# A change to a kernel

A Trainium2 kernel in Tile for eight cores. Each change is traced through the code before it is run; then its result is given, and at the end why.

## The inputs

From the reference program:

~~~python
kernel_name = 'mk_recurrent_d1_jaxref_r4_9406a7'
_drawn_inputs = setup_float32
def setup_float32(seed: int=0):
    np.random.seed(seed)
    _w = jnp.asarray
    def _L0_attn_setup():
        import jax, jax.numpy as jnp
        import numpy as np
        import math
        EMBED_DIM = 256
        NUM_HEADS = 16
        HEAD_DIM = EMBED_DIM // NUM_HEADS
        key = jax.random.key(0)
        ks = jax.random.split(key, 5)
        B, S, D = (2, 512, EMBED_DIM)
        s = 1.0 / math.sqrt(D)
        x = jax.random.normal(ks[0], (B, S, D), dtype=jnp.float32)
        W_qkv = jax.random.normal(ks[1], (3 * D, D), dtype=jnp.float32) * s
        b_qkv = jax.random.normal(ks[2], (3 * D,), dtype=jnp.float32) * 0.01
        W_out = jax.random.normal(ks[3], (D, D), dtype=jnp.float32) * s
        b_out = jax.random.normal(ks[4], (D,), dtype=jnp.float32) * 0.01
        return {'x': x, 'W_qkv': W_qkv, 'b_qkv': b_qkv, 'W_out': W_out, 'b_out': b_out}
    _L0_attn_in = _L0_attn_setup()
    def _L0_ffn_setup():
        import jax, jax.numpy as jnp
        import numpy as np
        B, S, H = (2, 1024, 256)
        I = 128
        E = 8
        TOPK = 2
        NGROUP = 2
        TOPK_GROUP = 1
        ROUTED_SCALE = 1.0
        def _silu(x):
            return x * jax.nn.sigmoid(x)
        key = jax.random.key(0)
        ks = jax.random.split(key, 9)
        def w(k, shape, s=0.05):
            return jax.random.normal(k, shape, dtype=jnp.float32) * s
        return {'hidden_states': jax.random.normal(ks[0], (B, S, H), dtype=jnp.float32), 'router_weight': w(ks[1], (E, H)), 'correction_bias': w(ks[2], (E,)), 'w_gate': w(ks[3], (E, H, I)), 'w_up': w(ks[4], (E, H, I)), 'w_down': w(ks[5], (E, I, H)), 'sw_gate': w(ks[6], (H, I)), 'sw_up': w(ks[7], (H, I)), 'sw_down': w(ks[8], (I, H))}
    _L0_ffn_in = _L0_ffn_setup()
    _d = {'L0_attn_x': _L0_attn_in['x'], 'L0_attn_W_qkv': _L0_attn_in['W_qkv'], 'L0_attn_b_qkv': _L0_attn_in['b_qkv'], 'L0_attn_W_out': _L0_attn_in['W_out'], 'L0_attn_b_out': _L0_attn_in['b_out'], 'L0_ffn_router_weight': _L0_ffn_in['router_weight'], 'L0_ffn_correction_bias': _L0_ffn_in['correction_bias'], 'L0_ffn_w_gate': _L0_ffn_in['w_gate'], 'L0_ffn_w_up': _L0_ffn_in['w_up'], 'L0_ffn_w_down': _L0_ffn_in['w_down'], 'L0_ffn_sw_gate': _L0_ffn_in['sw_gate'], 'L0_ffn_sw_up': _L0_ffn_in['sw_up'], 'L0_ffn_sw_down': _L0_ffn_in['sw_down']}
    _x0 = _d['L0_attn_x']
    _d['L0_attn_x'] = jax.random.normal(jax.random.fold_in(jax.random.key(0), 1), (4, 2048, 256), dtype=_x0.dtype)
    del _x0
    return _d
def setup_float32(seed=0):
    import zlib
    import numpy as np
    out = dict(_drawn_inputs(seed))
    spreads = {}
    factors = {'L0_attn_b_qkv': 35.608,
     'L0_attn_b_out': 44.359,
     'L0_ffn_correction_bias': 14.972,
     'L0_ffn_router_weight': 3.602}
    for name, (base, spread) in spreads.items():
        noise = np.random.default_rng([zlib.crc32(name.encode()), seed]).standard_normal(out[name].shape)
        drawn = base * np.exp(spread * noise) if base else spread * noise
        out[name] = jnp.asarray(drawn.astype(out[name].dtype))
    for name, factor in factors.items():
        out[name] = (out[name] * factor).astype(out[name].dtype)
    return out
def setup_inputs():
    return {k: jnp.asarray(v).astype(jnp.bfloat16) for k, v in setup_float32(0).items()}
~~~

## The kernel

This version passes the check below. Parts that the changes do not touch are left out, as marked.

~~~python
import math
import ml_dtypes
import numpy as np
import concourse.bass as bass
import concourse.tile as tile
from concourse import mybir
F32 = mybir.dt.float32
BF = mybir.dt.bfloat16
ALU = mybir.AluOpType
AF = mybir.ActivationFunctionType
ENG = mybir.EngineType
NH = 16
# ... lines 13 to 16 left out
def _consts():
# ... lines 18 to 20 left out
    for half in range(2):
        vp = l if half == 0 else (l // 128) * 128 + 127 - (l % 128)
        pos[half, 0] = 1.0
        pos[half, 1] = vp & ~7
        pos[half, 2] = vp & 7
        pos[half, 3] = 1.0
    aug = np.zeros((3, 2, 4, 4, 32), np.float32)
    slopes = 2.0 ** (-np.arange(NH) / 2.0)
    for h in range(NH):
        g, hh = divmod(h, 4)
# ... lines 31 to 33 left out
        q, k = aug[:, 0, g, hh], aug[:, 1, g, hh]
# ... lines 35 to 44 left out
    em = np.exp(-slopes[None, :, None] * dmat[:, None, :])
    ident = np.eye(128)
    sel = np.zeros((128, 128))
    for hh in range(4):
        sel[32 * hh + 16, 32 * hh : 32 * hh + 32] = 1.0
    vec = np.zeros((128, 2), np.float32)
    r = p % 32
    vec[:, 0] = np.where((r >= 16) & (r < 24), -1.0, 1.0)
    vec[:, 1] = np.where((r >= 16) & (r < 24), 0.0, 1.0)
# ... lines 54 to 61 stand in the diff
    out = []
    for kt in range(16):
        lo, hi = max(q0, 128 * kt - w), min(q1, 128 * kt + 128 + w)
        if lo >= hi:
            continue
        d0, d1 = 128 * kt, 128 * kt + 128
        for a, b, v in ((lo, min(hi, d0), 1), (max(lo, d0), min(hi, d1), 2), (max(lo, d1), hi, 0)):
            if a < b:
# ... lines 70 to 93 stand in the diff
    tot = [len(p) for p in per]
    idx = [0] * 4
# ... lines 96 to 102 stand in the diff
    items = []
    for i in range(0, n, 3):
# ... lines 105 to 112 stand in the diff
    pos_d = nc.inline_tensor(pos_np, name="pos_rows")
    aug_d = nc.inline_tensor(aug_np, name="aug_rows")
    em_d = nc.inline_tensor(em_np, name="diag_decay")
    misc_d = nc.inline_tensor(misc_np, name="ident_sel")
# ... lines 117 to 119 left out
    x_in = ins["L0_attn_x"]
    out = outs[0]
    v = nc.vector
    with tc.sbuf_pool(name="const", bufs=1) as cp, tc.sbuf_pool(name="work", bufs=1) as wp, \
            tc.psum_pool(name="ps", bufs=1) as pp, \
            tc.manual_schedule(engines={ENG.PE, ENG.Activation, ENG.DVE, ENG.SP}):
        T = lambda pool, shape, dt, name, **kw: pool.tile(shape, dt, name=name, **kw)
        W = lambda shape, dt, tag, bufs=2: wp.tile(shape, dt, name=tag, tag=tag, bufs=bufs)
        xs = [T(cp, [128, 4, 256], BF, f"x{i}") for i in range(4)]
        misc = T(cp, [128, 2, 128], BF, "misc")
        ident = misc[:, 0, :]
        sel4 = misc[:, 1, :].rearrange("p (h m) -> p h m", m=32)[:, :, 0]
        wn = W([128, 3, 512], BF, "P", 5)[:].rearrange("p a (b k) -> p (a b) k", b=2)
        posr = T(cp, [128, 2048], BF, "posr")
        augt = T(cp, [128, 2, 4, 128], BF, "augt")
        vec = T(cp, [128, 2], F32, "vec")
        bvb = T(cp, [128, 256], BF, "bvb")
        em = T(cp, [128, 16, 128], BF, "em")
        rw = T(cp, [8, 256], BF, "rw")
        cb = T(cp, [128, 8], BF, "cb")
        wo = T(cp, [128, 2, 256], BF, "wo")
        bob = T(cp, [128, 256], BF, "bob")
        wg = T(cp, [128, 9, 2, 128], BF, "wg")
        wu = T(cp, [128, 9, 2, 128], BF, "wu")
        wd = T(cp, [128, 9, 256], BF, "wd")
        wqk = T(cp, [128, 2, 2, 4, 4, 32], BF, "wqk")
        wv = T(cp, [128, 2, 256], BF, "wv")
        wop = T(cp, [128, 2, 4, 4, 32], BF, "wop")
        woT = T(cp, [128, 4, 256], BF, "woT")
        xnT = [T(cp, [128, 2, 512], BF, f"xnT{i}") for i in range(4)]
        xT = {}
        KT = [[T(cp, [128, 512], BF, f"KT{g}_{t}") for t in range(4)] for g in range(4)]
        QT = [[T(cp, [128, 3, 512], BF, f"QT{g}_{c}") for c in range(2)] for g in range(4)]
        V = [T(cp, [128, 4, 16, 18], BF, f"V{t}") for t in range(4)]
        gate = T(cp, [128, 8, 256], BF, "gate")
        xb = T(cp, [128, 8, 256], BF, "xb")
        hT = {}
# ... lines 157 to 163 stand in the diff
        acc = pp.tile([128, 512], F32, name="acc")
        h_sp = nc.sync.partition_id() % 2
        h_act = nc.scalar.partition_id() % 2
        h_dve = v.partition_id() % 2
# ... lines 168 to 178 stand in the diff
        nc.gpsimd.memset(mhalf[:], -0.5)
        nc.sync.dma_start(out=posr[0:4, 0:512], in_=pos_d[bass.ds(h_sp, 1), :, 0:512].rearrange("a r l -> (a r) l"))
        nc.gpsimd.dma_start(out=augt[0:3, :, :, :].rearrange("p a g m -> p (a g m)"), in_=aug_d[:, :])
        bq = ins["L0_attn_b_qkv"]
# ... lines 183 to 187 left out
        nc.scalar.dma_start(out=em[:, 12:16, :], in_=em_d[:, 1536:2048].rearrange("p (h i) -> p h i", h=4))
        nc.sync.dma_start(out=wn[:, 4:6, :], in_=ins["L0_attn_W_qkv"][512:768, :].rearrange("(r p) k -> p r k", p=128))
        nc.sync.dma_start(out=bvb[:], in_=bq[512:768].rearrange("(o d) -> o d", o=1).to_broadcast([128, 256]))
# ... lines 191 to 198 left out
        nc.sync.dma_start(out=em[:, 0:12, :], in_=em_d[:, 0:1536].rearrange("p (h i) -> p h i", h=12))
        nc.sync.dma_start(out=rw[:], in_=ins["L0_ffn_router_weight"][:, :])
        nc.sync.dma_start(out=cb[:], in_=ins["L0_ffn_correction_bias"][:].rearrange("(o e) -> o e", o=1).to_broadcast([128, 8]))
        for dst, big, small in ((wg, "w_gate", "sw_gate"), (wu, "w_up", "sw_up")):
            for k in range(2):
                nc.sync.dma_start(out=dst[:, 0:8, k, :], in_=ins["L0_ffn_" + big][:, 128 * k : 128 * k + 128, :].rearrange("e p i -> p e i"))
            nc.sync.dma_start(out=dst[:, 8, :, :], in_=ins["L0_ffn_" + small][:, :].rearrange("(k p) i -> p k i", p=128))
        nc.sync.dma_start(out=wd[:, 0:8, :], in_=ins["L0_ffn_w_down"][:, :, :].rearrange("e p h -> p e h"))
        nc.sync.dma_start(out=wd[:, 8, :], in_=ins["L0_ffn_sw_down"][:, :])
        nc.sync.dma_start(out=wo[:], in_=ins["L0_attn_W_out"][:, :].rearrange("(r p) k -> p r k", p=128))
        nc.sync.dma_start(out=bob[:], in_=ins["L0_attn_b_out"][:].rearrange("(o d) -> o d", o=1).to_broadcast([128, 256]))
# ... lines 210 to 213 left out
        def ps_s(name="S"):
            return pp.tile([128, 3, 512], F32, name=name, tag="S", bufs=2)
        state = {"tail": False, "t": 0}
        def ps_m(name="m", dt=F32):
            if state["tail"]:
                return ps_s(name)[:, 0, :]
            return pp.tile([128, 512 if dt == F32 else 1024], dt, name=name, tag="m", bufs=1)[:]
        post = {}
        def later(n, fn):
            post.setdefault(state["t"] + n, []).append(fn)
        xns = {}
        def ln_a(tb):
            st = W([128, 4, 6], F32, "st")
            for j in range(4):
                v.bn_stats(st[:, j, :], xs[tb][:, j, :])
            for j in range(4):
                v.bn_aggr(stat[:, 4 * tb + j, :], st[:, j, :])
            blk = stat[:, 4 * tb : 4 * tb + 4, 1:2]
            v.tensor_scalar(blk, blk, 1e-5, None, ALU.add)
            nc.gpsimd.tensor_tensor(blk, blk, mhalf[:], ALU.pow)
        def ln_b(tb):
            xn = xns[tb] = W([128, 4, 256], BF, "xn", 3)
            for j in range(4):
                v.tensor_scalar(xn[:, j, :], xs[tb][:, j, :], stat[:, 4 * tb + j, 0:1],
                                stat[:, 4 * tb + j, 1:2], ALU.subtract, ALU.mult)
        def transpose_block(src, dst):
            pt = ps_m("pt", BF)
            pv = pt.rearrange("p (k j t) -> p k j t", k=2, j=4)
            for j in range(4):
                for k in range(2):
                    nc.tensor.transpose(pv[:, k, j, :], src[:, j, 128 * k : 128 * k + 128], ident)
            v.tensor_copy(dst if isinstance(dst, bass.AP) else dst[:], pv.rearrange("p k j t -> p k (j t)"))
        def transpose_raw(i):
            xT[i] = W([128, 4, 256], BF, "xn", 3)[:].rearrange("p a b -> p (a b)").rearrange("p (k n) -> p k n", k=2)
            transpose_block(xs[i], xT[i])
        def proj(a, g, tb, dst_ps):
            for k in range(2):
                nc.tensor.matmul(dst_ps, wqk[:, a, k, g, :, :].rearrange("p h m -> p (h m)"), xnT[tb][:, k, :],
                                 start=(k == 0), stop=False)
            nc.tensor.matmul(dst_ps, augt[:, a, g, :], posr[:, 512 * tb : 512 * tb + 512], start=False, stop=True)
        def proj_k(g, tb):
            ps = ps_m("pk")
            proj(1, g, tb, ps)
            v.tensor_copy(KT[g][tb][:], ps)
        def q_versions(q):
            v.tensor_scalar(q[:, 2, :], q[:, 0, :], vec[:, 1:2], None, ALU.mult)
            v.tensor_scalar(q[:, 1, :], q[:, 0, :], vec[:, 0:1], None, ALU.mult)
        def proj_q(g, c):
            ps = ps_m("pq")
            proj(0, g, c, ps)
            v.tensor_copy(QT[g][c][:, 0, :], ps)
            q_versions(QT[g][c])
        def proj_v(tb, jj, ps=None):
            ps = ps_m("pv") if ps is None else ps
            for j in (2 * jj, 2 * jj + 1):
                o = 256 * (j % 2)
                for k in range(2):
                    nc.tensor.matmul(ps[:, o : o + 256], xnT[tb][:, k, 128 * j : 128 * j + 128], wv[:, k, :],
                                     start=(k == 0), stop=(k == 1))
            v.tensor_tensor(
                V[tb][:, 2 * jj : 2 * jj + 2, :, 0:16], ps.rearrange("p (j h d) -> p j h d", j=2, h=16),
                bvb[:].rearrange("p (j h d) -> p j h d", j=1, h=16).to_broadcast([128, 2, 16, 16]), ALU.add)
        def prep_wo():
            pt = ps_m("pwo", BF)
# ... lines 278 to 282 left out
        R = lambda n: T(cp, [128, 8, 8], F32, n)
        B8 = lambda ap: ap.to_broadcast([128, 8, 8])
        raw = T(cp, [128, 72], F32, "rt_raw")
        t0, sc, sf, mk, oh, oh2, wt = (R(f"rt{i}") for i in range(7))
        S1 = lambda n: T(cp, [128, 16, 1], F32, n)
        pA, pB, pC, pD, gs = (S1(f"rg{i}") for i in range(5))
        gm = T(cp, [128, 8, 2], F32, "rt_gm")
# ... lines 290 to 295 stand in the diff
                nc.tensor.transpose(pt[:, 8 * k : 8 * k + 8], rw[:, 128 * k : 128 * k + 128], ident[0:8, 0:8])
            v.tensor_copy(rwT[:].rearrange("p k e -> p (k e)"), pt[:, 0:16])
        def router_b():
            lg = ps_m("plg")
# ... lines 300 to 306 left out
            mean8 = stat[:, 0:8, 0:1]
            rstd8 = stat[:, 0:8, 1:2]
            wsum = raw[:, 64:72].rearrange("p (o e) -> p o e", o=1).to_broadcast([128, 8, 8])
            v.tensor_tensor(t0[:], B8(mean8), wsum, ALU.mult)
# ... lines 311 to 360 stand in the diff
            v.tensor_copy(combT[:], pt2[0:64, 0:128])
            nc.sync.dma_start(out=comb_d[:, :], in_=combT[:])
            nc.sync.dma_start(out=cbb[:].rearrange("p t e l -> p (t e l)"),
                              in_=comb_d[:, :].rearrange("(o a) l -> o (a l)", o=1).to_broadcast([128, 8192]))
            nc.gpsimd.tensor_scalar(wd[:, 8, :], wd[:, 8, :], 0.5, None, ALU.mult)
            nc.gpsimd.tensor_scalar(bob[:], bob[:], 0.5, None, ALU.mult)
            nc.gpsimd.tensor_scalar(
                wop[:, :, :, :, 0:16].rearrange("p r g h d -> p r (g h) d"),
                wo[:].rearrange("p r (gh d) -> p r gh d", d=16), 0.5, None, ALU.mult)
        def ffn_pair(c, units):
            cell = {}
            def unit(u, e, q):
                if c not in hT:
                    hT[c] = cp.tile([128, 9, 512], BF, name=f"hT{c}", tag="hT", bufs=1)
                if u == 0:
                    cell["gu"] = W([128, 2, 2, 256], BF, "gu", 2)
                gu = cell["gu"]
                o = 256 * (q % 2)
                m = ps_m("fgu")
                for a, w in ((0, wg), (1, wu)):
                    for k in range(2):
                        nc.tensor.matmul(m[:, 256 * a : 256 * a + 256], w[:, e, k, :], xnT[c][:, k, o : o + 256],
                                         start=(k == 0), stop=(k == 1))
                v.tensor_copy(gu[:, u, :, :], m.rearrange("p (a n) -> p a n", a=2))
                if u == 1:
                    act()
            def act():
                gu = cell["gu"]
                p = W([128, 2, 256], F32, "fp")
                nc.gpsimd.tensor_tensor(p[:], gu[:, :, 0, :], gu[:, :, 1, :], ALU.mult)
                e, q = units[0]
                o = 256 * (q % 2)
                if e < 8:
                    nc.gpsimd.tensor_tensor(
                        p[:].rearrange("p u (t l) -> p u t l", t=2), p[:].rearrange("p u (t l) -> p u t l", t=2),
                        cbb[:, 2 * q : 2 * q + 2, e : e + 2, :].rearrange("p t u l -> p u t l"), ALU.mult)
                    dst = hT[c][:, e : e + 2, o : o + 256]
                else:
                    dst = hT[c][:, 8, :].rearrange("p (u n) -> p u n", u=2)
                th = W([128, 2, 256], F32, "ft")
                later(1, lambda: nc.scalar.activation(th[:], gu[:, :, 0, :], AF.Tanh, scale=0.5))
                def fin():
                    v.scalar_tensor_tensor(dst, th[:], 1.0, p[:], ALU.add, ALU.mult)
                    state[("h", c)] = state.get(("h", c), 0) + 1
                later(3, fin)
            return [lambda u=u, e=e, q=q: unit(u, e, q) for u, (e, q) in enumerate(units)]
        def ffn_down(c):
            cell = {}
            def part(j, s):
                if j == 0 and s == 0:
                    cell["y"] = W([128, 4, 256], BF, "ysb", 1)
                if s == 0:
                    cell["m"] = ps_m("fd")
                m = cell["m"]
                for e in (range(5), range(5, 9))[s]:
                    nc.tensor.matmul(m[:, 0:256], hT[c][:, e, 128 * j : 128 * j + 128], wd[:, e, :],
                                     start=(e == 0), stop=(e == 8))
                state["held"] = s == 0
                if s == 0:
                    return
                y = cell["y"]
                v.tensor_copy(y[:, j, :], m[:, 0:256])
                if j % 2 == 1:
                    th = W([128, 2, 256], F32, "ft")
                    t = 4 * c + j - 1
                    later(1, lambda: nc.scalar.activation(th[:], y[:, j - 1 : j + 1, :], AF.Tanh, scale=0.5))
                    def fin():
                        v.scalar_tensor_tensor(gate[:, t : t + 2, :], th[:], 1.0, y[:, j - 1 : j + 1, :], ALU.add, ALU.mult)
                        nc.gpsimd.tensor_tensor(xb[:, t : t + 2, :], gate[:, t : t + 2, :],
                                                bob[:].rearrange("p (o d) -> p o d", o=1).to_broadcast([128, 2, 256]), ALU.mult)
                        nc.gpsimd.tensor_tensor(xb[:, t : t + 2, :], xb[:, t : t + 2, :],
                                                xs[c][:, j - 1 : j + 1, :], ALU.add)
                        if j == 3:
                            state[("gate", c)] = True
                    later(3, fin)
# ... lines 436 to 442 stand in the diff
                    c = a // 512
                    nc.tensor.matmul(S[:, b, o : o + z - a],
                                     KT[g][kt // 4][r, 128 * (kt % 4) : 128 * (kt % 4) + 128],
                                     QT[g][c][r, ver, a - 512 * c : z - 512 * c],
                                     start=True, stop=True, skip_group_check=True)
            return S
        def emit_exp(item, S):
            P = W([128, 3, 512], BF, "P", 5)
            b = 0
            while b < len(item):
                e = b + 1
                while e < len(item) and item[e][2] == item[b][2]:
                    e += 1
                f = item[b][2]
                nc.scalar.activation(P[:, b:e, 0:f], S[:, b:e, 0:f], AF.Exp, scale=0.25)
# ... lines 458 to 605 stand in the diff
                b16 = pw[a][:, k, :].bitcast(BF)
                for r in range(2):
                    nc.tensor.transpose(b16[:, 128 * r : 128 * r + 128], wn[:, 2 * a + r, 128 * k : 128 * k + 128], ident)
                dst = wqk[:, a, k, :, :, 0:16]
                src = b16[:, 0:256].rearrange("p (g h d) -> p g h d", g=4, h=4)
                if k == 0:
                    v.tensor_copy(dst, src)
                else:
                    nc.scalar.copy(dst, src)
        ln_b(0)
        ptx = [pw[a][:, 2, :].bitcast(BF) for a in range(2)]
        for k in range(2):
            for j in range(4):
                nc.tensor.transpose(ptx[k][:, 128 * j : 128 * j + 128], xns[0][:, j, 128 * k : 128 * k + 128], ident)
        v.tensor_copy(xnT[0][:, 0, :], ptx[0][:, 0:512])
        nc.scalar.copy(xnT[0][:, 1, :], ptx[1][:, 0:512])
        pqk = ps_s("pqk")
        proj(0, 3, 0, pqk[:, 0, :])
        proj(1, 3, 0, pqk[:, 1, :])
        q = QT[3][0]
        v.tensor_copy(q[:, 0, :], pqk[:, 0, :])
# ... lines 627 to 638 stand in the diff
            while pend and n < limit:
                st = pend.pop(0)
                emit_pv(st)
                n += 1
# ... lines 643 to 666 stand in the diff
        while pend:
            flush_pv(9)
        state["tail"] = True
        t = n
        while fifo or post:
            state["t"] = t
            for fn in post.pop(t, []):
                fn()
            pop()
            t += 1
~~~

## The check

Each version is built for the chip and then run in the instruction-level simulator with its race detector on. The run must end, and the outputs must be finite and agree with the reference within bounds. A version can fail by a data race, a semaphore race, a deadlock, NaN or inf, wrong values, a read of memory that it has not written, or a refusal by the build. The simulator fills memory that was never written with NaN and refuses most reads of bytes that still belong to an earlier tile. Tile gives a tile its slot at its first write; tiles of one tag take their slots in the order in which the code first writes them, while other ready work may be reordered; a deadlock over slots is found when the kernel is built.

## Change 1, to the kernel above

~~~diff
--- before.py
+++ after.py
@@ -54,8 +54,9 @@
     misc = np.concatenate([ident, sel], 1)
     return (pos.astype(bf), aug.reshape(3, 1024).astype(bf), em.reshape(128, 2048).astype(bf),
             misc.astype(bf), vec)
-CHUNKS = [(0, 512), (512, 1024)]
+CHUNKS = [(0, 512), (512, 768), (768, 1024)]
 GROUPS = [3, 2, 1, 0]
+NC = len(CHUNKS)
 def _segments(h, c):
     w = WIN[h]
     q0, q1 = CHUNKS[c]
@@ -70,24 +71,22 @@
                 out.append((kt, a, b, v))
     return out
 def _banks(h, c):
-    banks = []
     segs = _segments(h, c)
-    for diag in (False, True):
-        cur, fill = [], 0
-        for kt, a, b, v in segs:
-            if (v == 2) != diag:
-                continue
-            while a < b:
-                n = min(b - a, 512 - fill)
-                cur.append((fill, kt, a, a + n, v))
-                fill += n
-                a += n
-                if fill == 512:
-                    banks.append((h, cur, fill, diag))
-                    cur, fill = [], 0
-        if cur:
-            banks.append((h, cur, fill, diag))
-    return sorted(banks, key=lambda b: (max(s[1] for s in b[1]), b[2] < 512))
+    diag, rest = [s for s in segs if s[3] == 2], [s for s in segs if s[3] != 2]
+    banks, cur, fill, nd = [], [], 0, 0
+    for kt, a, b, v in diag + rest:
+        while a < b:
+            n = min(b - a, 512 - fill)
+            cur.append((fill, kt, a, a + n, v))
+            fill += n
+            nd += n if v == 2 else 0
+            a += n
+            if fill == 512:
+                banks.append((h, cur, fill, nd, max(s[1] for s in cur)))
+                cur, fill, nd = [], 0, 0
+    if cur:
+        banks.append((h, cur, fill, nd, max(s[1] for s in cur)))
+    return sorted(banks, key=lambda b: (b[4] // 4 if c == 0 else 0, b[2] < 512, b[3] > 0))
 def _items(g, c):
     per = [_banks(4 * g + hh, c) for hh in range(4)]
     n = sum(len(p) for p in per)
@@ -96,7 +95,7 @@
     order, last = [], []
     while len(order) < n:
         best = min((hh for hh in range(4) if idx[hh] < tot[hh]),
-                   key=lambda hh: (hh in last[-2:], max(s[1] for s in per[hh][idx[hh]][1]) // 4, idx[hh] / tot[hh]))
+                   key=lambda hh: (hh in last[-2:], per[hh][idx[hh]][4] // 4 if c == 0 else 0, idx[hh] / tot[hh]))
         order.append(per[best][idx[best]])
         idx[best] += 1
         last.append(best)
@@ -105,8 +104,8 @@
         items.append(sorted(order[i : i + 3], key=lambda b: (-b[2], b[3])))
     return items
 class _Work:
-    def __init__(self, keys, fn, ready=None):
-        self.keys, self.fn, self.ready = keys, fn, ready or (lambda: True)
+    def __init__(self, keys, fn, ready=None, cost=0.5, urgent=False):
+        self.keys, self.fn, self.ready, self.cost, self.urgent = keys, fn, ready or (lambda: True), cost, urgent
 def kernel(tc, ins, outs):
     nc = tc.nc
     pos_np, aug_np, em_np, misc_np, vec_np = _consts()
@@ -157,7 +156,7 @@
         cbb = T(cp, [128, 8, 8, 128], BF, "cbb")
         stat = T(cp, [128, 16, 2], F32, "stat")
         mhalf = T(cp, [128, 4, 1], F32, "mhalf")
-        On = [[T(cp, [128, 512], BF, f"On{g}_{c}") for g in range(4)] for c in range(2)]
+        On = [[T(cp, [128, CHUNKS[c][1] - CHUNKS[c][0]], BF, f"On{g}_{c}") for g in range(4)] for c in range(NC)]
         rank = T(cp, [128, 8], F32, "rt_rank")
         ones = T(cp, [128, 128], BF, "ones")
         rwT = T(cp, [128, 2, 8], BF, "rwT")
@@ -168,11 +167,11 @@
         def load_x(e, hv, lt):
             start = hv * (128 * (15 - lt)) + (1 - hv) * (128 * lt)
             e.dma_start(out=xs[lt // 4][:, lt % 4, :], in_=x_in[0, bass.ds(start, 128), :])
-        nc.scalar.dma_start(out=wn[:, 0:4, :], in_=ins["L0_attn_W_qkv"][0:512, :].rearrange("(r p) k -> p r k", p=128))
         nc.gpsimd.dma_start(out=misc[:], in_=misc_d[:, :].rearrange("p (a b) -> p a b", a=2))
         for lt in range(0, 3):
             load_x(nc.sync, h_sp, lt)
         load_x(nc.scalar, h_act, 3)
+        nc.scalar.dma_start(out=wn[:, 0:4, :], in_=ins["L0_attn_W_qkv"][0:512, :].rearrange("(r p) k -> p r k", p=128))
         v.memset(wqk[:].bitcast(U32), 0)
         v.memset(posr[:, 0:512].bitcast(U32), 0)
         nc.gpsimd.memset(augt[:].bitcast(U32), 0)
@@ -290,6 +289,11 @@
         m1 = T(cp, [128, 8, 1], F32, "rt_m1")
         wtb = T(cp, [128, 64], BF, "rt_wtb")
         combT = T(cp, [64, 128], BF, "combT")
+        rops = []
+        class _Deferred:
+            def __getattr__(self, name):
+                return lambda *a, **k: rops.append(lambda: getattr(v, name)(*a, **k))
+        dv = _Deferred()
         def router_a():
             pt = ps_m("prw", BF)
             for k in range(2):
@@ -311,50 +315,48 @@
             v.tensor_tensor(t0[:], raw[:, 0:64].rearrange("p (t e) -> p t e", t=8), t0[:], ALU.subtract)
             v.tensor_tensor(t0[:], t0[:], B8(rstd8), ALU.mult)
             later(1, lambda: nc.scalar.activation(sc[:], t0[:], AF.Tanh, scale=0.5))
-            later(2, router_c)
+            later(2, lambda: (router_c(), router_d(), router_e()))
         def router_c():
-            v.tensor_scalar(sc[:], sc[:], 0.5, 0.5, ALU.mult, ALU.add)
+            dv.tensor_scalar(sc[:], sc[:], 0.5, 0.5, ALU.mult, ALU.add)
             cbf = cb[:].rearrange("p (o e) -> p o e", o=1).to_broadcast([128, 8, 8])
-            v.tensor_tensor(sf[:], sc[:], cbf, ALU.add)
+            dv.tensor_tensor(sf[:], sc[:], cbf, ALU.add)
             g4 = sf[:].rearrange("p t (g e) -> p (t g) e", g=2)
             e4 = [g4[:, :, i : i + 1] for i in range(4)]
-            v.tensor_tensor(pA[:], e4[0], e4[1], ALU.max)
-            v.tensor_tensor(pB[:], e4[0], e4[1], ALU.min)
-            v.tensor_tensor(pC[:], e4[2], e4[3], ALU.max)
-            v.tensor_tensor(pD[:], e4[2], e4[3], ALU.min)
-            v.tensor_tensor(gs[:], pA[:], pC[:], ALU.max)
-            v.tensor_tensor(pA[:], pA[:], pC[:], ALU.min)
-            v.tensor_tensor(pB[:], pB[:], pD[:], ALU.max)
-            v.tensor_tensor(pA[:], pA[:], pB[:], ALU.max)
-            v.tensor_tensor(gs[:], gs[:], pA[:], ALU.add)
+            dv.tensor_tensor(pA[:], e4[0], e4[1], ALU.max)
+            dv.tensor_tensor(pB[:], e4[0], e4[1], ALU.min)
+            dv.tensor_tensor(pC[:], e4[2], e4[3], ALU.max)
+            dv.tensor_tensor(pD[:], e4[2], e4[3], ALU.min)
+            dv.tensor_tensor(gs[:], pA[:], pC[:], ALU.max)
+            dv.tensor_tensor(pA[:], pA[:], pC[:], ALU.min)
+            dv.tensor_tensor(pB[:], pB[:], pD[:], ALU.max)
+            dv.tensor_tensor(pA[:], pA[:], pB[:], ALU.max)
+            dv.tensor_tensor(gs[:], gs[:], pA[:], ALU.add)
             gsv = gs[:].rearrange("p (t g) o -> p t (g o)", g=2)
-            v.tensor_tensor(gm[:, :, 0:1], gsv[:, :, 0:1], gsv[:, :, 1:2], ALU.is_ge)
-            v.tensor_tensor(gm[:, :, 1:2], gsv[:, :, 0:1], gsv[:, :, 1:2], ALU.is_lt)
-            v.tensor_tensor(mk[:].rearrange("p t (g e) -> p t g e", g=2),
+            dv.tensor_tensor(gm[:, :, 0:1], gsv[:, :, 0:1], gsv[:, :, 1:2], ALU.is_ge)
+            dv.tensor_tensor(gm[:, :, 1:2], gsv[:, :, 0:1], gsv[:, :, 1:2], ALU.is_lt)
+            dv.tensor_tensor(mk[:].rearrange("p t (g e) -> p t g e", g=2),
                             sf[:].rearrange("p t (g e) -> p t g e", g=2),
                             gm[:].rearrange("p t (g o) -> p t g o", o=1).to_broadcast([128, 8, 2, 4]), ALU.mult)
-            later(1, router_d)
         def router_d():
             rk = rank[:].rearrange("p (o e) -> p o e", o=1).to_broadcast([128, 8, 8])
             def argmax(dst):
-                v.tensor_reduce(m1[:], mk[:], mybir.AxisListType.X, ALU.max)
-                v.tensor_tensor(dst[:], mk[:], B8(m1[:]), ALU.is_equal)
-                v.tensor_tensor(dst[:], dst[:], rk, ALU.mult)
-                v.tensor_reduce(m1[:], dst[:], mybir.AxisListType.X, ALU.max)
-                v.tensor_tensor(dst[:], B8(m1[:]), rk, ALU.is_equal)
+                dv.tensor_reduce(m1[:], mk[:], mybir.AxisListType.X, ALU.max)
+                dv.tensor_tensor(dst[:], mk[:], B8(m1[:]), ALU.is_equal)
+                dv.tensor_tensor(dst[:], dst[:], rk, ALU.mult)
+                dv.tensor_reduce(m1[:], dst[:], mybir.AxisListType.X, ALU.max)
+                dv.tensor_tensor(dst[:], B8(m1[:]), rk, ALU.is_equal)
             argmax(oh)
-            v.scalar_tensor_tensor(mk[:], oh[:], -1e30, mk[:], ALU.mult, ALU.add)
+            dv.scalar_tensor_tensor(mk[:], oh[:], -1e30, mk[:], ALU.mult, ALU.add)
             argmax(oh2)
-            later(1, router_e)
         def router_e():
-            v.tensor_tensor(oh[:], oh[:], oh2[:], ALU.add)
-            v.tensor_tensor(wt[:], oh[:], sc[:], ALU.mult)
-            v.tensor_reduce(m1[:], wt[:], mybir.AxisListType.X, ALU.add)
-            v.tensor_scalar(m1[:], m1[:], 1e-20, None, ALU.add)
-            v.reciprocal(m1[:], m1[:])
-            v.tensor_tensor(wt[:], wt[:], B8(m1[:]), ALU.mult)
-            v.tensor_scalar(wtb[:], wt[:].rearrange("p t e -> p (t e)"), 0.5, None, ALU.mult)
-            state["comb"] = True
+            dv.tensor_tensor(oh[:], oh[:], oh2[:], ALU.add)
+            dv.tensor_tensor(wt[:], oh[:], sc[:], ALU.mult)
+            dv.tensor_reduce(m1[:], wt[:], mybir.AxisListType.X, ALU.add)
+            dv.tensor_scalar(m1[:], m1[:], 1e-20, None, ALU.add)
+            dv.reciprocal(m1[:], m1[:])
+            dv.tensor_tensor(wt[:], wt[:], B8(m1[:]), ALU.mult)
+            dv.tensor_scalar(wtb[:], wt[:].rearrange("p t e -> p (t e)"), 0.5, None, ALU.mult)
+            rops.append(lambda: state.update(comb=True))
         def router_f():
             pt2 = ps_m("prt", BF)
             nc.tensor.transpose(pt2[0:64, 0:128], wtb[:], ident)
@@ -436,7 +438,7 @@
             return [lambda j=j, s=s: part(j, s) for j in range(4) for s in range(2)]
         def emit_qk(item):
             S = ps_s()
-            for b, (h, segs, fill, diag) in enumerate(item):
+            for b, (h, segs, fill, nd, top) in enumerate(item):
                 g, hh = divmod(h, 4)
                 r = slice(32 * hh, 32 * hh + 32)
                 for (o, kt, a, z, ver) in segs:
@@ -458,148 +460,167 @@
                 b = e
             return P
         def emit_diag(item, P):
-            for b, (h, segs, fill, diag) in enumerate(item):
-                if diag:
-                    pa = P[:, b, 0:fill].rearrange("p (k i) -> p k i", i=128)
-                    v.tensor_tensor(pa, pa, em[:, h : h + 1, :].to_broadcast([128, fill // 128, 128]), ALU.mult)
+            for b, (h, segs, fill, nd, top) in enumerate(item):
+                if nd:
+                    pa = P[:, b, 0:nd].rearrange("p (k i) -> p k i", i=128)
+                    v.tensor_tensor(pa, pa, em[:, h : h + 1, :].to_broadcast([128, nd // 128, 128]), ALU.mult)
         def emit_pv(st):
-            for b, (h, segs, fill, diag) in enumerate(st["item"]):
+            for b, (h, segs, fill, nd, top) in enumerate(st["item"]):
                 hh = h % 4
                 for (o, kt, a, z, ver) in segs:
                     grp = st["grp"]
                     grp["left"][hh] -= 1
-                    nc.tensor.matmul(acc[32 * hh : 32 * hh + 17, a % 512 : a % 512 + z - a],
+                    q0 = CHUNKS[st["c"]][0]
+                    nc.tensor.matmul(acc[32 * hh : 32 * hh + 17, a - q0 : z - q0],
                                      V[kt // 4][:, kt % 4, h, 0:17], st["P"][:, b, o : o + z - a],
                                      start=not grp["started"][hh], stop=(grp["left"][hh] == 0), skip_group_check=True)
                     grp["started"][hh] = True
             if st["last"]:
                 finish_group(st["g"], st["c"])
         def finish_group(g, c):
+            n = CHUNKS[c][1] - CHUNKS[c][0]
+            nt = n // 128
             o = W([128, 512], BF, "oa")
-            v.tensor_copy(o[:], acc[:])
+            v.tensor_copy(o[:, 0:n], acc[:, 0:n])
             cell = {}
             def den():
                 m = ps_m("dn")
-                for j in range(4):
+                for j in range(nt):
                     nc.tensor.matmul(m[:, 4 * j : 4 * j + 4], o[:, 128 * j : 128 * j + 128], sel4, start=True, stop=True)
                 rc = W([128, 16], F32, "rc")
-                v.reciprocal(rc[:], m[:, 0:16])
+                v.reciprocal(rc[:, 0 : 4 * nt], m[:, 0 : 4 * nt])
                 rb = cell["rb"] = W([128, 16, 32], BF, "rb")
-                v.tensor_copy(rb[:], rc[:].rearrange("p (a o) -> p a o", o=1).to_broadcast([128, 16, 32]))
+                v.tensor_copy(rb[:, 0 : 4 * nt, :],
+                              rc[:, 0 : 4 * nt].rearrange("p (a o) -> p a o", o=1).to_broadcast([128, 4 * nt, 32]))
             def mul():
                 m = ps_m("db")
                 rb = cell["rb"][:].rearrange("p (j h) m -> p j (h m)", j=4)
-                for j in range(4):
+                for j in range(nt):
                     nc.tensor.matmul(m[:, 128 * j : 128 * j + 128], rb[:, j, :], ident, start=True, stop=True)
-                v.tensor_tensor(On[c][g][:], o[:], m, ALU.mult)
-                if g == 0:
+                v.tensor_tensor(On[c][g][:], o[:, 0:n], m[:, 0:n], ALU.mult)
+                if g == GROUPS[-1]:
                     state[("on", c)] = True
             at = 1 if state.get("held") else 0
-            fifo[at:at] = [_Work((), den), _Work((), mul)]
+            fifo[at:at] = [_Work((), den, None, 0.15, True), _Work((), mul, None, 0.25, True)]
         obs = {}
         def out_tile(c, j):
+            nt = (CHUNKS[c][1] - CHUNKS[c][0]) // 128
             if c not in obs:
-                obs[c] = T(cp, [128, 4, 256], BF, f"ob{c}")
-            t = 4 * c + j
+                obs[c] = T(cp, [128, nt, 256], BF, f"ob{c}")
+            t = CHUNKS[c][0] // 128 + j
             m = ps_m("op")
             for g in range(4):
                 nc.tensor.matmul(m[:, 0:256], On[c][g][:, 128 * j : 128 * j + 128], woT[:, g, :],
                                  start=(g == 0), stop=(g == 3))
             tmp = W([128, 256], BF, "et")
             v.tensor_tensor(tmp[:], m[:, 0:256], gate[:, t, :], ALU.mult)
-            slot = h_dve * (3 - j) + (1 - h_dve) * j
+            slot = h_dve * (nt - 1 - j) + (1 - h_dve) * j
             v.tensor_tensor(obs[c][:, bass.ds(slot, 1), :].rearrange("p o d -> p (o d)"), tmp[:], xb[:, t, :], ALU.add)
-            if j == 3:
+            if j == nt - 1:
                 gather(c, obs[c])
         def gather(c, ob):
-            every = {c: cp.tile([128, 8, 1024], BF, name=f"every{c}", tag="every", bufs=1)}
-            with tc.collective(replica_groups=[list(range(8))], shared_outs=[every[c][:]], sems=1) as cc:
+            q0, q1 = CHUNKS[c]
+            nt = (q1 - q0) // 128
+            every = {c: cp.tile([128, 8192], BF, name=f"every{c}", tag="every", bufs=1)}
+            ev = every[c][:, 0 : 2048 * nt].rearrange("p (r f) -> p r f", r=8)
+            with tc.collective(replica_groups=[list(range(8))], shared_outs=[ev], sems=1) as cc:
                 (recv,) = cc.sems
-                cc.remote_dma_broadcast_einops(every[c][:], ob[:].rearrange("p j d -> p (j d)"), remote_sem=recv,
+                cc.remote_dma_broadcast_einops(ev, ob[:].rearrange("p j d -> p (j d)"), remote_sem=recv,
                                                repeat="R p f -> S p R f")
-                cc.wait_inc(recv, 16, acquire=[every[c][:]])
-            for r in range(8):
-                b, half = divmod(r, 2)
-                ev = every[c][:, r, :].rearrange("p (j d) -> p j d", j=4)
-                lo = 512 * c if half == 0 else 1536 - 512 * c
-                eng = nc.scalar if c == 1 and r % 2 else nc.sync
-                eng.dma_start(out=out[b, lo : lo + 512, :].rearrange("(j p) d -> p j d", p=128), in_=ev)
+                cc.wait_inc(recv, 16, acquire=[ev])
+            ev = ev.rearrange("p (b h) (j d) -> p h b j d", h=2, j=nt)
+            for half in range(2):
+                lo = q0 if half == 0 else 2048 - q1
+                eng = nc.scalar if c == NC - 1 and half else nc.sync
+                for b in range(4):
+                    eng.dma_start(out=out[b, lo : lo + q1 - q0, :].rearrange("(j p) d -> p j d", p=128), in_=ev[:, half, b])
         steps = []
-        for c in range(2):
+        for c in range(NC):
             for g in GROUPS:
                 items = _items(g, c)
                 grp = {"left": [0] * 4, "started": [False] * 4}
                 for it in items:
-                    for (h, segs, fill, diag) in it:
+                    for (h, segs, fill, nd, top) in it:
                         grp["left"][h % 4] += len(segs)
                 for n, it in enumerate(items):
                     steps.append({"item": it, "g": g, "c": c, "grp": grp, "last": n == len(items) - 1})
         def needs(st):
-            ks = {("q", st["g"], st["c"])}
-            for (h, segs, fill, diag) in st["item"]:
+            ks = {("q", st["g"], CHUNKS[st["c"]][0] // 512)}
+            for (h, segs, fill, nd, top) in st["item"]:
                 for s in segs:
                     ks.add(("k", st["g"], s[1] // 4))
                     ks.add(("v", s[1] // 4))
             return ks
         dve_fifo, fifo = [], []
-        add = lambda keys, fn, ready=None: fifo.append(_Work(keys, fn, ready))
+        add = lambda keys, fn, ready=None, cost=0.5: fifo.append(_Work(keys, fn, ready, cost))
         done = set()
         def run(w):
             w.fn()
             done.update(w.keys)
         def ln_ready(tb):
             return lambda: ("ln", tb) in done
-        add([("v", 0)], lambda: (proj_v(0, 0)))
-        add([("v", 0)], lambda: (proj_v(0, 1)))
-        for tb in range(1, 4):
+        for jj in range(2):
+            add([("v", 0)], lambda jj=jj: proj_v(0, jj), None, 0.55)
+        for tb in range(2, 4):
             dve_fifo.append(_Work([("lna", tb)], lambda tb=tb: ln_a(tb)))
             dve_fifo.append(_Work([("ln", tb)], lambda tb=tb: ln_b(tb)))
-            add([], lambda tb=tb: transpose_block(xns[tb], xnT[tb]), ln_ready(tb))
-            add([("k", 3, tb)], lambda tb=tb: proj_k(3, tb), ln_ready(tb))
+        for tb in range(1, 4):
+            add([], lambda tb=tb: transpose_block(xns[tb], xnT[tb]), ln_ready(tb), 0.45)
+            add([("k", 3, tb)], lambda tb=tb: proj_k(3, tb), ln_ready(tb), 0.8)
             for jj in range(2):
-                add([("v", tb)], lambda tb=tb, jj=jj: proj_v(tb, jj), ln_ready(tb))
+                add([("v", tb)], lambda tb=tb, jj=jj: proj_v(tb, jj), ln_ready(tb), 0.55)
+        for i in range(2):
+            add([], lambda i=i: transpose_raw(i), None, 0.45)
+        add([], router_a, None, 0.1)
+        add([], router_b, None, 0.5)
         for g in (2, 1, 0):
-            add([("q", g, 0)], lambda g=g: proj_q(g, 0))
+            add([("q", g, 0)], lambda g=g: proj_q(g, 0), None, 0.8)
             for tb in range(4):
-                add([("k", g, tb)], lambda g=g, tb=tb: proj_k(g, tb))
-            if g == 2:
-                for i in range(2):
-                    add([], lambda i=i: transpose_raw(i))
-                add([], router_a)
-                add([], router_b)
+                add([("k", g, tb)], lambda g=g, tb=tb: proj_k(g, tb), None, 0.8)
             if g == 1:
-                add([], router_f, lambda: state.get("comb"))
-        add([], prep_wo)
-        for c in range(2):
-            us = [(e, q) for q in (2 * c, 2 * c + 1) for e in range(8)] + [(8, 2 * c), (8, 2 * c + 1)]
+                add([], router_f, lambda: state.get("comb"), 0.1)
+        add([], prep_wo, None, 0.45)
+        def ffn(blk):
+            us = [(e, q) for q in (2 * blk, 2 * blk + 1) for e in range(8)] + [(8, 2 * blk), (8, 2 * blk + 1)]
             for i in range(0, 18, 2):
-                for f in ffn_pair(c, us[i : i + 2]):
-                    add([], f)
-            if c == 0:
-                add([("q", 3, 1)], lambda: proj_q(3, 1))
-                add([("q", 2, 1)], lambda: proj_q(2, 1))
-            for f in ffn_down(c):
-                add([], f, lambda c=c: state.get(("h", c)) == 9)
-            for j in range(4):
-                add([], lambda c=c, j=j: out_tile(c, j), lambda c=c: state.get(("on", c)) and state.get(("gate", c)))
-            if c == 0:
-                add([("q", 1, 1)], lambda: proj_q(1, 1))
-                add([("q", 0, 1)], lambda: proj_q(0, 1))
+                for f in ffn_pair(blk, us[i : i + 2]):
+                    add([], f, None, 0.55)
+            for f in ffn_down(blk):
+                add([], f, lambda: state.get(("h", blk)) == 9, 0.6)
+        def outs_of(c):
+            q0, q1 = CHUNKS[c]
+            for j in range((q1 - q0) // 128):
+                add([], lambda j=j: out_tile(c, j), lambda: state.get(("on", c)) and state.get(("gate", q0 // 512)), 0.55)
+        ffn(0)
+        for g in GROUPS[:2]:
+            add([("q", g, 1)], lambda g=g: proj_q(g, 1), None, 0.8)
+        outs_of(0)
+        for g in GROUPS[2:]:
+            add([("q", g, 1)], lambda g=g: proj_q(g, 1), None, 0.8)
+        ffn(1)
+        for c in range(1, NC):
+            outs_of(c)
+        total = sum(w.cost for w in fifo)
+        spent = [0.0]
         def pop(q=fifo):
             for i, w in enumerate(q):
                 if w.ready():
                     q.pop(i)
                     run(w)
+                    if q is fifo and not w.urgent:
+                        spent[0] += w.cost
                     return True
             return False
         def force(keys):
             while any(k in w.keys for w in fifo for k in keys):
-                tbs = [w for w in fifo if not w.ready()]
-                w = fifo[0]
-                while not w.ready() and dve_fifo:
+                while not fifo[0].ready() and dve_fifo:
                     pop(dve_fifo)
                 pop()
         ln_a(0)
+        warm = ps_m("warm")
+        for i in range(14):
+            nc.tensor.matmul(warm[:], wqk[:, 0, 0, 0, :, :].rearrange("p h m -> p (h m)"),
+                             wqk[:].rearrange("p a k g h m -> p (a k g h m)")[:, 0:512], start=True, stop=True)
         pw = [ps_s("pw0"), ps_s("pw1")]
         for a in range(2):
             for k in range(2):
@@ -627,12 +648,16 @@
         nc.scalar.copy(KT[3][0][:], pqk[:, 1, :])
         q_versions(q)
         done.update([("q", 3, 0), ("k", 3, 0)])
-        b16 = pqk[:, 2, :].bitcast(BF)
+        steps[0]["S"] = emit_qk(steps[0]["item"])
+        ln_a(1)
+        b16 = ps_m("pwv", BF)
         for k in range(2):
             for r in range(2):
                 nc.tensor.transpose(b16[:, 256 * k + 128 * r : 256 * k + 128 * r + 128], wn[:, 4 + r, 128 * k : 128 * k + 128], ident)
-        nc.scalar.copy(wv[:].rearrange("p k n -> p (k n)"), b16[:, 0:512])
+        v.tensor_copy(wv[:].rearrange("p k n -> p (k n)"), b16[:, 0:512])
         v.memset(acc[:], 0.0)
+        ln_b(1)
+        done.add(("ln", 1))
         pend = []
         def flush_pv(limit):
             n = 0
@@ -643,24 +668,35 @@
                 if st["last"]:
                     break
         n = len(steps)
-        steps[0]["S"] = emit_qk(steps[0]["item"])
+        cost_of = lambda st: sum(0.05 + b[2] / 1200 for b in st["item"])
+        act_total = sum(cost_of(st) for st in steps[:-3])
+        act = 0.0
         for t in range(n):
             state["t"] = t
             st = steps[t]
-            for u in range(t, min(n, t + 4)):
-                force(needs(steps[u]) if u > 0 else ())
             st["P"] = emit_exp(st["item"], st["S"])
+            act += cost_of(st)
             for fn in post.pop(t, []):
                 fn()
             if t + 1 < n:
+                force({k for k in needs(steps[t + 1]) if k[0] != "v"})
                 steps[t + 1]["S"] = emit_qk(steps[t + 1]["item"])
             if t >= 1:
                 emit_diag(steps[t - 1]["item"], steps[t - 1]["P"])
             if t >= 2:
                 pend.append(steps[t - 2])
             pop(dve_fifo)
-            pop()
+            for fn in rops[:4]:
+                fn()
+            del rops[:4]
+            if fifo and fifo[0].urgent:
+                pop()
+            k = 0
+            while k < 2 and fifo and spent[0] < total * act / act_total:
+                pop()
+                k += 1
             if len(pend) >= 2:
+                force({k for st in pend[:2] for k in needs(st)})
                 flush_pv(2)
         emit_diag(steps[n - 1]["item"], steps[n - 1]["P"])
         pend.extend(steps[n - 2 :])
~~~

### Trace

1. The hunks in order.
 - `CHUNKS` becomes (0,512), (512,768), (768,1024), and `NC` is 3.
 - `_banks` packs diagonal columns first, then the rest. Its tuple is (h, segs, fill, nd, top).
 - `_Work` gains `cost` and `urgent`.
 - `On` takes the chunk width.
 - The load of `wn[:, 0:4]` moves behind `load_x` on the scalar queue.
 - The router ops go through `_Deferred` into `rops`.
 - `emit_diag`, `emit_pv`, `finish_group`, `out_tile` and `gather` take chunk widths. `every` becomes flat [128, 8192], bufs=1.
 - The fifo is reordered and paced by cost.
 - 14 warm matmuls write tag "m". `pwv` moves from `pqk[:, 2]` to tag "m". `ln_a(1)` and `ln_b(1)` move to the prelude.
 - The four-step look-ahead `force` becomes one force before `emit_qk` and one before `flush_pv`.

2. Bank packing. For c=0 a head's diagonal segments are kt 0..3, 128 columns each: one bank with fill=512, nd=512, top=3. For c=1 they are kt 4 and 5, so nd=256 at offsets 0..255, then up to 256 other columns. Does `P[:, b, 0:nd]` cover diagonal columns only? Since `diag + rest` is walked in order and a bank starts at fill 0, yes. Chunk edges are multiples of 128, so `nd // 128` is exact.

3. Step 0 is issued early with only ("q",3,0) and ("k",3,0) done. Each head owns at least the diagonal bank with top=3, and the sort for c=0 starts with `b[4] // 4`, so each head's first bank has top//4 = 0. The first three picks are different heads because of `hh in last[-2:]`. Only `KT[3][0]` and `QT[3][0]` are read. Both are written before the call, by the copies of `pqk` and `q_versions(q)`.

4. Later Q, K and V. Before `emit_qk(t+1)`, `force` covers all keys but "v"; before `flush_pv(2)`, the keys of `pend[:2]` are forced. For c=2, 768//512 = 1 names `QT[g][1]`, the same tile that `c = a // 512` reads. `while pend: flush_pv(9)` has no force, but the last groups reuse V blocks. Any V work is at the head of the fifo, and pacing has run far past it by then. This closes.

5. Prelude slots. Tag "S" (2 buffers): pw0, pw1, pqk, S(0). S(0) waits for pw1, whose readers (copies into `wqk` and `xnT[0]`) are written earlier. S(1) waits for pqk, whose readers precede the loop. Tag "m": warm has no reader and frees after its matmuls; `pwv` follows, then `v.tensor_copy(wv...)`. Warm reads `wqk`, which `v.memset(wqk[:].bitcast(U32), 0)` has filled, so no NaN enters. Its output is [128,512] F32, one bank, as the Trainium skill's page on PSUM requires.

6. The "xn" tag has 3 buffers: xns 0, 1, 2, 3, then xT 0, 1. xns[3] waits for xns[0], read only in the prelude. xT[0] waits for xns[1], read by `transpose_block(xns[1], ...)`. Can `pop` skip an unready transpose of block 2 and take `transpose_raw(0)` first? `dve_fifo` yields lna2, ln2, lna3, ln3 at steps 0..3. Pacing gives at most two pops a step, and the first six items (two v0, then block 1) are ready. Forces run `dve_fifo` first. It closes.

7. PV accumulation. `a - q0 : z - q0` stays in 0..255 for c=1 and 2. The first matmul per head has start=True, clears the bits over bank and quadrant, and later columns then overwrite or add, as the Trainium skill's PSUM page gives. Each head has its own quadrant (32*hh). The zero rows 17..31 come from the memset of `acc`.

8. `finish_group` with nt=2: `o[:, 0:256]`, `m[:, 0:8]`, `rb[:, 0:8, :]` are written, and only j=0,1 are read. `On[c][g]` has width 256. No unwritten column is used.

9. Output rows. For c=1, half 1: lo = 2048-768 = 1280, two tiles. Local tiles 4 and 5 were loaded from global tiles 11 and 10, that is rows 1408 and 1280; slot nt-1-j places tile 4 at 1 and tile 5 at 0. c=2 gives 1024. c=0 gives 1536. All correct. `ev[:, half, b]` after `(b h)` equals rank 2b+half. `every` has one slot for three collectives; each new one waits for the earlier tile's readers, and `shared_outs` hands the peers the permission as it already did.

10. Router. 14 + 11 + 8 = 33 entries in `rops`, four a step, nine steps, starting two steps after `router_b`; "comb" is set ten steps after it. Could an FFN pair read `cbb` before `router_f`? Between them lie 15 projections at 0.8 and `prep_wo`, about 12.5 of cost. The total is about 59, so pacing spreads this over more than ten steps unless forces for groups 2, 1 and 0 crowd together. Once it is ready, `router_f` is taken before any FFN unit, being ahead of them in the fifo. Group 3 alone, with slopes 2^-6 and less, takes many steps. It closes with margin.

11. Held "m" slot. `ffn_down` part s=0 holds "m" until s=1. Pops take the first ready item, and (j,1) follows (j,0). `finish_group` inserts at index 1 while held. For block 1 to break this, `outs_of(0)` would have to stay ahead unready during block 1's down parts. It needs on(0) and gate(0), both long set after 18 further units. It closes.

12. Is a burst possible at the change to c=1? `force` of ("q",3,1) pops every remaining unit of `ffn(0)` in one step. "gu" has 2 buffers and its release needs the `later(1, ...)` tanh, written after `emit_exp(t+1)`, which needs `emit_qk(t+1)`, written after the burst on PE. A third whole pair in one burst would close a cycle. Costs up to that point are about 32 of 59.2, so roughly 0.5 of `act_total` must lie in c=0 for the burst to stay within two pairs. The windows `WIN` are left out, so the share cannot be computed. In the earlier version the same force came three steps sooner with one pop a step; the new pacing allows two pops and excludes the last three steps from `act_total`, which brings work forward. This stays an open risk, not a shown failure.

13. Weighing: indices, slots, first writes and accumulation all close. A deadlock over "gu" at the first chunk change is the one possible fault and hangs on unprinted windows. The riskiest new access, the early `emit_qk(steps[0]["item"])`, is closed by the sort key `b[4] // 4 if c == 0`. A pass is forecast, with deadlock the main alternative.

Verdict before the run: it passes the check (chance of passing: 60 in 100).

### Result

The version deadlocked.

~~~text
concourse.bass_interp.DeadlockException: Deadlock detected!
Tile fp_1600 (needed by I-1601, InstTensorTensor from kernel.py::392) is waiting for a slot of tag 'fp' (without tag= or offset=, a tile's tag is its name) of pool 'work' (bufs=2); all of that tag's slots are held by fp_1536, fp_1583.
Tile fgu_1611 (needed by I-1612, InstMatmult from kernel.py::384) is waiting for a slot of tag 'm' of pool 'ps' (bufs=1); all of that tag's slots are held by fgu_1605.
Tile gu_1604 (needed by I-1610, InstTensorCopy from kernel.py::386) is waiting for a slot of tag 'gu' (without tag= or offset=, a tile's tag is its name) of pool 'work' (bufs=2); all of that tag's slots are held by gu_1570, gu_1587.
If the tiles on a line above must be live at the same time, raise bufs= for their tag or give some of them another tag.
Core 0, ins I-1602, InstTensorTensor from kernel.py::396 deadlocked waiting for instruction I-1601, InstTensorTensor from kernel.py::392 to complete in instruction I-1602
Core 0, ins I-1613, InstMatmult from kernel.py::384 deadlocked waiting for instruction I-1612, InstMatmult from kernel.py::384 to start in instruction I-1613
Core 0, ins I-1614, InstMatmult from kernel.py::384 deadlocked waiting for instruction I-1613, InstMatmult from kernel.py::384 to start in instruction I-1614
Core 0, ins I-1616, InstTensorCopy from kernel.py::386 deadlocked waiting for instruction I-1613, InstMatmult from kernel.py::384 to complete in instruction I-1616
Core 0, ins I-1616, InstTensorCopy from kernel.py::386 deadlocked waiting for instruction I-1615, InstMatmult from kernel.py::384 to complete in instruction I-1616
Core 0, ins I-1616, InstTensorCopy from kernel.py::386 deadlocked waiting for instruction I-1610, InstTensorCopy from kernel.py::386 to start in instruction I-1616
Core 0, ins I-1618, InstTensorTensor from kernel.py::392 deadlocked waiting for instruction I-1610, InstTensorCopy from kernel.py::386 to complete in instruction I-1618
[cut]
~~~

## Trying a fix

Step 12 found this: tiles `gu_1570`, `gu_1587` and `gu_1604` are 17 numbers apart, so three pairs were written without a loop step between them. `fp_1583` and `fp_1536` hold the `fp` slots. The repair here lets ("q", 3, 1) be forced without the units ahead of it.

~~~diff
--- before.py
+++ after.py
@@ -585,5 +585,5 @@
             for i in range(0, 18, 2):
                 for f in ffn_pair(blk, us[i : i + 2]):
-                    add([], f, None, 0.55)
+                    add([], f, lambda: blk == 0 or state.get(("gate", 0)), 0.55)
             for f in ffn_down(blk):
                 add([], f, lambda: state.get(("h", blk)) == 9, 0.6)
@@ -613,8 +613,16 @@
             return False
         def force(keys):
+            late = [k for k in keys if k[0] == "q" and k[2] == 1]
+            keys = [k for k in keys if k not in late]
             while any(k in w.keys for w in fifo for k in keys):
                 while not fifo[0].ready() and dve_fifo:
                     pop(dve_fifo)
                 pop()
+            for w in [w for w in fifo if any(k in w.keys for k in late)]:
+                if state.get("held"):
+                    pop()
+                fifo.remove(w)
+                run(w)
+                spent[0] += w.cost
         ln_a(0)
         warm = ps_m("warm")
~~~

No force runs FFN units now, so at most two start per step and each `gu`, `fp` and `ft` release is written before the reuse. `proj_q(g, 1)` needs only `xnT[1]`, long written; a held `m` is finished first. With projections gone early, `ffn(1)` could overtake `ffn_down(0)` and block on the single `hT` slot, hence the gate. The three gathers, never reached so far, remain the main risk. Chance of passing: 72 in 100.

The patched version passed the check.

The patch cures the fault for the check: the run confirms that the build no longer closes a cycle; it was not run on a chip. The new `ready` test was not run alone. `proj_q(g, 1)` does not need "only `xnT[1]`": `proj` also reads `wqk`, `augt` and `posr`, and the load of `posr` beyond column 511 stands in lines left out. Nor is every "fp" release written before the reuse: two pops a step can finish a pair in each of three successive steps, and the third pair's "fp" write then comes before the first pair's `fin`. That alone makes only the Pool engine wait, while DVE can still reach `fin`. `ffn(1)` loses its overlap with `ffn_down(0)`. Units of `ffn(0)` can still pass an unready `router_f`, which fills `cbb`.

## Why change 1 failed

The burst writes three "gu" tiles in one step, and the tag has two slots. The copy I-1610 into `gu_1604` waits on DVE for a slot. The slot of `gu_1570` is free only after its `later(1, ...)` tanh, which stands behind the next `emit_exp`, and that needs the scores that PE computes after the burst. PE is stopped at I-1612, which waits for the "m" slot of `fgu_1605`, and I-1610 itself must read that tile. The wait of `fp_1600` ties in the Pool engine: `fp_1536`, from before these three pairs, is freed by a `later(3, fin)` that stands behind I-1610 on DVE. The slot counts come from `W(..., "gu", 2)` and the default `bufs=2` of `W` for "fp". Before the change the unconditional `pop()` of every step likely drained the units before `force` could meet them.

On a chip. The build stops while the instructions are being ordered, so no program exists and nothing reaches a chip.

The trace in hindsight. Step 12 found the right burst, then left it "an open risk" because `WIN` is unprinted; step 13 forecast a pass. Its cost recount holds: 32.1 of 59.2, or 0.54, is reached with the last unit of `ffn(0)`; the `ffn_down` parts, 4.8 more, also stand before ("q",3,1), but `pop` skips them while they are not ready.

The share of c=0 could have been bounded. `_segments` clips keys to 0..2047, which takes at least as many from queries 0 to 511 as from 512 to 1023 whatever the window, so c=0 cannot exceed about half of the exp work, except for the three steps that `act_total` drops. Even 0.5 leaves about 2.5 of cost, four to five units; clipping and the two-pop limit leave more.

Step 12 also asked for a third whole pair. Its first unit is enough, since that unit's copy already writes the third "gu" tile. The step missed "fp", which `later(3, fin)` holds longer than "gu".

It said that the new pacing "brings work forward", but a pop held to `total * act / act_total` can also hold units back where the old loop popped every step. The old `force` came two steps sooner, not three: it covered step t+3 at step t, and the new one covers step t+1.

To carry over. When a change repaces a work queue whose items hold slots until callbacks of later steps, count how many items a forced drain can emit inside one step, together with the slots still held from earlier steps, against the tag's `bufs`. Where the count is over, ask whether the engine that waits for the slot must get past that wait before the release can run: only then is it a deadlock. Bound the backlog rather than leave it open.
